# A change to a kernel

A Trainium2 kernel in raw Bass. Each change is traced through the code before it is run; then its result is given, and at the end why.

## The inputs

From the reference program:

~~~python
kernel_name = 'mk_decoder_preln_d1_seqx_r4_a5c9f9'
~~~

The reference program's inputs, by name, type and shape:

~~~text
x: float32 [16, 256, 256]
ctx_1024: float32 [16, 256, 256]
L0_attn_w_qkv: float32 [256, 768]
L0_attn_w_out: float32 [256, 256]
L0_attn_b_out: float32 [256]
L0_xattn_ln_media_w: float32 [256]
L0_xattn_ln_media_b: float32 [256]
L0_xattn_ln_lat_w: float32 [256]
L0_xattn_ln_lat_b: float32 [256]
L0_xattn_Wq: float32 [256, 512]
L0_xattn_Wk: float32 [256, 512]
L0_xattn_Wv: float32 [256, 512]
L0_xattn_Wout: float32 [512, 256]
L0_ffn_Wm: float32 [256, 256]
L0_ffn_bm: float32 [256]
L0_ffn_expert_emb: float32 [32, 16]
L0_ffn_W1: float32 [16, 32, 128]
L0_ffn_b1: float32 [16, 128]
L0_ffn_W2: float32 [16, 128, 32]
L0_ffn_b2: float32 [16, 32]
L0_ffn_Wo: float32 [256, 256]
L0_ffn_bo: float32 [256]
~~~

## The kernel

This version passes the check below. Parts that the changes do not touch are left out, as marked.

~~~python
from contextlib import ExitStack
import numpy as np
import concourse.bass as bass
from concourse import mybir
F32 = mybir.dt.float32
F16 = mybir.dt.float16
ALU = mybir.AluOpType
ACT = mybir.ActivationFunctionType
AX = mybir.AxisListType.X
P = 128
B, S, D = 16, 256, 256
TILES = B * S // P
QT = S // P
EPS = 1e-5
H1, DH1 = 16, 16
H2, DH2 = 8, 64
INNER = H2 * DH2
KV = 2 * S
HF, HD, E, I = 8, 32, 16, 128
CH = 512
CHUNKS = B * S // CH
CT_ = CH // P
class Count:
    def __init__(self, sem, credit):
        self.sem, self.credit = sem, credit
    def at(self, n):
        return n + self.credit
class Env:
    def __init__(self, nc, name):
        self.nc, self.name, self.ctx = nc, name, ExitStack()
    def __enter__(self):
        self.ctx.__enter__()
        return self
    def __exit__(self, *a):
        return self.ctx.__exit__(*a)
    def sb(self, name, shape, dt=F32):
        return self.ctx.enter_context(self.nc.sbuf_tensor(f"{self.name}_{name}", shape, dt))
    def psum(self, name, banks=1):
        shape = [P, 512] if banks == 1 else [P, banks, 512]
        return self.ctx.enter_context(self.nc.psum_tensor(f"{self.name}_ps_{name}", shape, F32))
    def sem(self, name, credit=0):
        return Count(self.ctx.enter_context(self.nc.semaphore(f"{self.name}_{name}")), credit)
    def block(self):
        return self.ctx.enter_context(self.nc.Block())
def ln_statistics(nc, dve, env, x, n, mean_var, done, at=0):
    raw = env.sb(f"ln_raw{at}", [P, n, 6])
    for t in range(n):
        nc.vector.bn_stats(raw[:, t, :], x(t)).then_inc(done.sem, 1)
    for t in range(n):
        dve.wait_ge(done.sem, done.at(at + t + 1))
        nc.vector.bn_aggr(mean_var[:, t, :], raw[:, t, :]).then_inc(done.sem, 1)
def refine_rsqrt(nc, dve, rstd, var, tmp, step, at):
    nc.vector.reciprocal(rstd, rstd).then_inc(step.sem, 1)
    dve.wait_ge(step.sem, at + 1)
    nc.vector.tensor_tensor(tmp, rstd, rstd, ALU.mult).then_inc(step.sem, 1)
    dve.wait_ge(step.sem, at + 2)
    nc.vector.tensor_tensor(tmp, tmp, var, ALU.mult).then_inc(step.sem, 1)
    dve.wait_ge(step.sem, at + 3)
    nc.vector.tensor_scalar(tmp, tmp, -0.5, 1.5, ALU.mult, ALU.add).then_inc(step.sem, 1)
    dve.wait_ge(step.sem, at + 4)
    nc.vector.tensor_tensor(rstd, rstd, tmp, ALU.mult).then_inc(step.sem, 1)
    dve.wait_ge(step.sem, at + 5)
    return at + 5
W_SCALE = 256.0
A_SCALE = 16.0
PROJECTED = 1.0 / (A_SCALE * W_SCALE)
Q_SCALE = K_SCALE = 16.0
S_SCALE = DH1 ** -0.5 / (Q_SCALE * K_SCALE)
def self_attention(nc, X, C, ident, x_raw, c_raw, qk_parts, x_in, context, ident_in, w_qkv, w_out, b_out, rope):
    PAIRS = H1 // 2
    HP = PAIRS // 2
    with Env(nc, "p1") as env:
        wf = env.sb("wf", [P, 2, 5 * D])
        wh = env.sb("wh", [P, 2, 5 * D], F16)
        wl = env.sb("wl", [P, 2, 5 * D], F16)
        wout = env.sb("wout", [P, 2, D])
        bout = env.sb("bout", [P, QT, D])
        cs = env.sb("cs", [P, 2 * S])
        mv = env.sb("mv", [P, TILES, 2])
        var = env.sb("var", [P, TILES])
        rstd = env.sb("rstd", [P, TILES])
        ntmp = env.sb("ntmp", [P, TILES])
        xn = env.sb("xn", [P, QT, D])
        xh = env.sb("xh", [P, 2, S], F16)
        xl = env.sb("xl", [P, 2, S], F16)
        rt = env.sb("rt", [P, 2, 2 * S])
        qkf = env.sb("qkf", [P, 2, S])
        parts = env.sb("parts", [P, 2, 2, S], F16)
        qs = env.sb("qs", [96, PAIRS, S], F16)
        ks = env.sb("ks", [96, PAIRS, 2, S], F16)
        v = env.sb("v", [P, QT, H1, 2 * DH1])
        prob = env.sb("prob", [P, 2, QT, 2, S])
        smax = env.sb("smax", [P, 2, QT, 2])
        nmax = env.sb("nmax", [P, 2, QT, 2])
        pT = env.sb("pT", [P, 8, 2, S])
        oT = env.sb("oT", [P, 4, S])
        rinv = env.sb("rinv", [P, 2 * QT * 4])
        warm = env.sb("warm", [P, 2])
        on = env.sb("on", [P, QT, D])
        onT = env.sb("onT", [P, 2, S])
        res = env.sb("res", [P, QT, D])
        ps_s = [env.psum(f"s{i}") for i in range(2)]
        ps_t = [env.psum(f"t{i}") for i in range(2)]
        ps_o = env.psum("o")
        ps_p = [env.psum(f"p{i}") for i in range(2)]
        ps_m = env.psum("m")
        x_first, x_loaded, w_loaded = env.sem("x_first"), env.sem("x_loaded"), env.sem("w_loaded")
        wf_loaded, filled = env.sem("wf_loaded"), env.sem("filled")
        stats, std_ready, step = env.sem("stats"), env.sem("std_ready"), env.sem("step")
        wh_ready, wl_ready = env.sem("wh_ready"), env.sem("wl_ready")
        wrot_ready, c_loaded = env.sem("wrot_ready"), env.sem("c_loaded")
        xn_ready = env.sem("xn_ready")
        xnT_ps = env.sem("xnT_ps")
        xh_ready = env.sem("xh_ready")
        xT_ready = env.sem("xT_ready")
        qk_ps = env.sem("qk_ps")
        qk_mul = env.sem("qk_mul", 2)
        qk_sum = env.sem("qk_sum", 2)
        hi_ready = env.sem("hi_ready")
        lo_ready = env.sem("lo_ready", 2)
        stored = env.sem("stored", 32)
        q_stacked = env.sem("q_stacked")
        k_stacked = env.sem("k_stacked")
        v_ps = env.sem("v_ps", 1)
        v_ready = env.sem("v_ready", 1)
        s_ps = env.sem("s_ps", 16)
        smax_ready = env.sem("smax_ready")
        nmax_ready = env.sem("nmax_ready")
        exp_done = env.sem("exp_done", 4)
        pT_ps = env.sem("pT_ps", 4)
        pT_act = env.sem("pT_act", 1)
        pT_dve = env.sem("pT_dve", 1)
        o_ps = env.sem("o_ps", 2)
        oT_ready = env.sem("oT_ready", 1)
        o_tok = env.sem("o_tok", 2)
        rinv_ready = env.sem("rinv_ready")
        on_ready = env.sem("on_ready", 3)
        onT_ps = env.sem("onT_ps", 1)
        onT_ready = env.sem("onT_ready")
        out_ps = env.sem("out_ps", 2)
        res_ready = env.sem("res_ready", 1)
        x_done = env.sem("x_done")
        warmed = env.sem("warmed", 1)
        block = env.block()
        W_ALL = 16 * 5
        FIRST = 8
        ROPE_STEP = (1, 2, 5, 6)
        @block.sync
        def _(sp):
            sp.sem_inc(stored.sem, stored.credit)
            xv = x_in.rearrange("b (t p) d -> p (b t) d", p=P)
            sp.dma_start(X[:, 0:FIRST, :], xv[:, 0:FIRST, :]).then_inc(x_first.sem, 16)
            sp.dma_start(wf[:, :, 0:3 * D], w_qkv.rearrange("(k p) n -> p k n", p=P)).then_inc(wf_loaded.sem, 16)
            sp.dma_start(ident[:], ident_in).then_inc(w_loaded.sem, 16)
            sp.dma_start(cs[:], rope).then_inc(w_loaded.sem, 16)
            for n in range(FIRST, TILES, FIRST):
                sp.dma_start(X[:, n:n + FIRST, :], xv[:, n:n + FIRST, :]).then_inc(x_loaded.sem, 16)
            sp.dma_start(wout[:], w_out.rearrange("(k p) n -> p k n", p=P)).then_inc(w_loaded.sem, 16)
            for t in range(QT):
                sp.dma_start(bout[:, t, :], b_out.rearrange("(a n) -> a n", a=1).broadcast_to([P, D])
                             ).then_inc(w_loaded.sem, 16)
            cv = context.rearrange("b (t p) d -> p (b t) d", p=P)
            for n in range(4):
                sp.dma_start(C[:, 8 * n:8 * n + 8, :], cv[:, 8 * n:8 * n + 8, :]).then_inc(c_loaded.sem, 16)
            sp.wait_ge(filled.sem, 3)
            def stack(b, n):
                half = n // 2
                pairs = slice(HP * half, HP * half + HP)
                sp.wait_ge(lo_ready.sem, lo_ready.at(4 * b + n + 1))
                sp.dma_start(qk_parts[n], parts[:, n % 2, :, :]).then_inc(stored.sem, 16)
                sp.wait_ge(stored.sem, stored.at(16 * (4 * b + n + 1)))
                for r in range(3):
                    if n % 2 == 0:
                        src = qk_parts[n, :, (0, 0, 1)[r], :].rearrange("(u a) s -> a u s", u=HP)
                        sp.dma_start(qs[32 * r:32 * r + 32, pairs, :], src).then_inc(q_stacked.sem, 16)
                    else:
                        src = qk_parts[n, :, (0, 1, 0)[r], :].rearrange("(u h j) s -> h j u s", u=HP, h=2)
                        for hh in range(2):
                            row = 32 * r + DH1 * hh
                            sp.dma_start(ks[row:row + DH1, pairs, hh, :], src[hh]).then_inc(k_stacked.sem, 16)
            with sp.Fori(0, B) as b:
                for n in range(4):
                    stack(b, n)
        @block.vector
        def _(dve):
            for c in (qk_mul, pT_dve, on_ready, res_ready):
                dve.sem_inc(c.sem, c.credit)
            nc.vector.memset(warm[:], 0.0).then_inc(filled.sem, 1)
            nc.vector.memset(v[:], 1.0).then_inc(filled.sem, 1)
            nc.vector.memset(ks[:], 0.0).then_inc(filled.sem, 1)
            def statistics(tiles, at, step_at):
                first, n = tiles.start, len(tiles)
                ln_statistics(nc, dve, env, lambda t: X[:, first + t, :], n, mv[:, first:first + n], stats, at)
                dve.wait_ge(stats.sem, at + 2 * n)
                own = slice(first, first + n)
                nc.vector.tensor_scalar(var[:, own], mv[:, own, 1], EPS, None, ALU.add).then_inc(stats.sem, 1)
                dve.wait_ge(std_ready.sem, 1 + (at > 0))
                refine_rsqrt(nc, dve, rstd[:, own], var[:, own], ntmp[:, own], step, step_at)
            dve.wait_ge(wf_loaded.sem, 16)
            for half in range(2):
                for k in range(2):
                    src = wf[:, k, 0:2 * D].rearrange("p (h j) -> p h j", j=DH1)
                    dst = wf[:, k, 3 * D:].rearrange("p (h j) -> p h j", j=DH1)
                    nc.vector.tensor_copy(dst[:, :, 8 * half:8 * half + 8],
                                          src[:, :, 8 - 8 * half:16 - 8 * half]).then_inc(wrot_ready.sem, 1)
            dve.wait_ge(x_first.sem, 16)
            statistics(range(FIRST), 0, 0)
            def split_weights():
                dve.wait_ge(wh_ready.sem, 1)
                nc.vector.scalar_tensor_tensor(wl[:].rearrange("p k n -> p (k n)"), wf[:].rearrange("p k n -> p (k n)"),
                                               W_SCALE, wh[:].rearrange("p k n -> p (k n)"), ALU.mult, ALU.subtract
                                               ).then_inc(wl_ready.sem, 1)
            def later_stats(b):
                for t in range(QT):
                    nc.vector.bn_stats(x_raw[:, bass.ds(QT * b + t, 1), :].rearrange("p a s -> p (a s)"),
                                       X[:, bass.ds(QT * b + t, 1), :].rearrange("p a d -> p (a d)"))
            def context_stats(b):
                for t in range(QT):
                    nc.vector.bn_stats(c_raw[:, bass.ds(QT * b + t, 1), :].rearrange("p a s -> p (a s)"),
                                       C[:, bass.ds(QT * b + t, 1), :].rearrange("p a d -> p (a d)"))
            def normalise(b):
                if not isinstance(b, int) or b > 0:
                    dve.wait_ge(xnT_ps.sem, xnT_ps.at(b))
                for t in range(QT):
                    nc.vector.tensor_scalar(xn[:, t, :], X[:, bass.ds(QT * b + t, 1), :].rearrange("p a d -> p (a d)"),
                                            mv[:, bass.ds(QT * b + t, 1), 0:1].rearrange("p a d -> p (a d)"),
                                            rstd[:, bass.ds(QT * b + t, 1)],
                                            ALU.subtract, ALU.mult).then_inc(xn_ready.sem, 1)
            def rope_mul(b, n):
                dve.wait_ge(qk_ps.sem, qk_ps.at(4 * b + n + 1))
                dve.wait_ge(qk_sum.sem, qk_sum.at(4 * b + n - 1))
                nc.vector.tensor_tensor(rt[:, n % 2, :], ps_p[n % 2][:], cs[:], ALU.mult).then_inc(qk_mul.sem, 1)
            def low_x(b):
                dve.wait_ge(xh_ready.sem, xh_ready.at(b + 1))
                nc.vector.scalar_tensor_tensor(xl[:].rearrange("p k s -> p (k s)"), ps_m[:], A_SCALE,
                                               xh[:].rearrange("p k s -> p (k s)"), ALU.mult, ALU.subtract
                                               ).then_inc(xT_ready.sem, 1)
            def maxima(b, u):
                for qt in range(QT):
                    dve.wait_ge(s_ps.sem, s_ps.at(16 * b + 2 * u + qt + 1))
                    nc.vector.tensor_reduce(smax[:, u % 2, qt, :], ps_s[qt][:].rearrange("p (h k) -> p h k", h=2),
                                            AX, ALU.max).then_inc(smax_ready.sem, 1)
                    dve.wait_ge(smax_ready.sem, smax_ready.at(16 * b + 2 * u + qt + 1))
                    nc.vector.tensor_scalar(nmax[:, u % 2, qt, :], smax[:, u % 2, qt, :], -S_SCALE, None, ALU.mult
                                            ).then_inc(nmax_ready.sem, 1)
            def evacuate_pT(b, u):
                h = 2 * u + 1
                dve.wait_ge(pT_ps.sem, pT_ps.at(16 * b + h + 1))
                dve.wait_ge(o_ps.sem, o_ps.at(4 * b + h // 4 - 1))
                nc.vector.tensor_copy(pT[:, h % 8, :, :], ps_t[1][:].rearrange("p (k q) -> p k q", k=2)
                                      ).then_inc(pT_dve.sem, 1)
            def over_sums(b, a):
                dve.wait_ge(o_tok.sem, o_tok.at(2 * b + a + 1))
                blocks = ps_m[:].rearrange("p (r c) -> p r c", c=2 * DH1)
                nc.vector.reciprocal(rinv[:], blocks[:, :, DH1]).then_inc(rinv_ready.sem, 1)
                dve.wait_ge(rinv_ready.sem, rinv_ready.at(2 * b + a + 1))
                dve.wait_ge(onT_ps.sem, onT_ps.at(b))
                for g in range(2):
                    rows = slice(QT * 4 * g, QT * 4 * (g + 1))
                    cols = slice((2 * a + g) * 4 * DH1, (2 * a + g + 1) * 4 * DH1)
                    ins = nc.vector.tensor_tensor(
                        on[:, :, cols].rearrange("p t (h j) -> p t h j", j=DH1),
                        blocks[:, rows, 0:DH1].rearrange("p (t h) j -> p t h j", t=QT),
                        rinv[:, rows].rearrange("p (t h) -> p t h", t=QT).unsqueeze(3).broadcast_to([P, QT, 4, DH1]),
                        ALU.mult)
                ins.then_inc(on_ready.sem, 1)
            def finish(b):
                dve.wait_ge(out_ps.sem, out_ps.at(b + 1))
                nc.vector.tensor_tensor(res[:], ps_m[:].rearrange("p (t d) -> p t d", t=QT), bout[:], ALU.add
                                        ).then_inc(res_ready.sem, 1)
                dve.wait_ge(res_ready.sem, res_ready.at(b + 1))
                nc.vector.tensor_tensor(X[:, bass.ds(QT * b, QT), :], X[:, bass.ds(QT * b, QT), :], res[:],
                                        ALU.add).then_inc(x_done.sem, 1)
            def body(b, before, more, ahead):
                for u in range(PAIRS):
                    maxima(b, u)
                    if u >= 1:
                        evacuate_pT(b, u - 1)
                    elif before:
                        evacuate_pT(b - 1, PAIRS - 1)
                    if more and u == 1:
                        low_x(b + 1)
                    if before and u == 2:
                        over_sums(b - 1, 1)
                    if before and u == 4:
                        finish(b - 1)
                    if more and u in ROPE_STEP:
                        rope_mul(b + 1, ROPE_STEP.index(u))
                    if u == 0:
                        context_stats(b)
                    if u == 3 and ahead:
                        normalise(b + 2)
                    if u == 6:
                        over_sums(b, 0)
                    if before and u == 7:
                        dve.wait_ge(x_done.sem, x_done.at(b))
                        later_stats(b - 1)
            normalise(0)
            split_weights()
            low_x(0)
            dve.wait_ge(w_loaded.sem, W_ALL)
            for n in range(4):
                rope_mul(0, n)
            normalise(1)
            dve.wait_ge(x_loaded.sem, 16 * (TILES // FIRST - 1))
            statistics(range(FIRST, TILES), 2 * FIRST + 1, 5)
            dve.wait_ge(c_loaded.sem, 64)
            body(0, False, True, True)
            with dve.Fori(1, B - 2) as b:
                body(b, True, True, True)
            body(B - 2, True, True, False)
            body(B - 1, True, False, False)
            evacuate_pT(B - 1, PAIRS - 1)
            over_sums(B - 1, 1)
            finish(B - 1)
            dve.wait_ge(x_done.sem, x_done.at(B))
            later_stats(B - 1)
        @block.gpsimd
        def _(pool):
            for c in (qk_sum, lo_ready):
                pool.sem_inc(c.sem, c.credit)
            def rope_add(b, n):
                pool.wait_ge(qk_mul.sem, qk_mul.at(4 * b + n + 1))
                pool.wait_ge(lo_ready.sem, lo_ready.at(4 * b + n - 1))
                nc.gpsimd.tensor_tensor(qkf[:, n % 2, :], rt[:, n % 2, 0:S], rt[:, n % 2, S:2 * S], ALU.add
                                        ).then_inc(qk_sum.sem, 1)
                pool.wait_ge(s_ps.sem, s_ps.at(16 * (b - 1) + 8 * (n // 2) + 8))
                pool.wait_ge(hi_ready.sem, hi_ready.at(4 * b + n + 1))
                nc.gpsimd.tensor_tensor(parts[:, n % 2, 1, :], qkf[:, n % 2, :], parts[:, n % 2, 0, :], ALU.subtract
                                        ).then_inc(lo_ready.sem, 1)
            with pool.Fori(0, B) as b:
                for n in range(4):
                    rope_add(b, n)
        @block.scalar
        def _(act):
            for c in (v_ready, exp_done, pT_act, oT_ready, warmed):
                act.sem_inc(c.sem, c.credit)
            def roots(tiles, at):
                act.wait_ge(stats.sem, at)
                nc.scalar.activation(rstd[:, tiles], var[:, tiles], ACT.Sqrt).then_inc(std_ready.sem, 1)
            act.wait_ge(wrot_ready.sem, 4)
            nc.scalar.activation(wh[:], wf[:], ACT.Copy, scale=W_SCALE).then_inc(wh_ready.sem, 1)
            roots(slice(0, FIRST), 2 * FIRST + 1)
            act.wait_ge(filled.sem, 2)
            def high_x(b):
                act.wait_ge(xnT_ps.sem, xnT_ps.at(b + 1))
                act.wait_ge(v_ps.sem, v_ps.at(b))
                nc.scalar.activation(xh[:], ps_m[:].rearrange("p (k s) -> p k s", k=2), ACT.Copy, scale=A_SCALE
                                     ).then_inc(xh_ready.sem, 1)
            def high_part(b, n):
                act.wait_ge(qk_sum.sem, qk_sum.at(4 * b + n + 1))
                act.wait_ge(stored.sem, stored.at(16 * (4 * b + n - 1)))
                nc.scalar.activation(parts[:, n % 2, 0, :], qkf[:, n % 2, :], ACT.Copy).then_inc(hi_ready.sem, 1)
            def evacuate_v(b):
                act.wait_ge(v_ps.sem, v_ps.at(b + 1))
                act.wait_ge(o_ps.sem, o_ps.at(4 * b))
                for t in range(QT):
                    ins = nc.scalar.activation(v[:, t, :, 0:DH1],
                                               ps_p[1][:, t * D:(t + 1) * D].rearrange("p (h j) -> p h j", h=H1), ACT.Copy,
                                               scale=PROJECTED)
                ins.then_inc(v_ready.sem, 1)
            def exponentials(b, u):
                for qt in range(QT):
                    act.wait_ge(nmax_ready.sem, nmax_ready.at(16 * b + 2 * u + qt + 1))
                    act.wait_ge(pT_ps.sem, pT_ps.at(16 * b + 2 * u - 2))
                    for hh in range(2):
                        nc.scalar.activation(prob[:, u % 2, qt, hh, :], ps_s[qt][:, hh * S:(hh + 1) * S], ACT.Exp,
                                             scale=S_SCALE, bias=nmax[:, u % 2, qt, hh:hh + 1]
                                             ).then_inc(exp_done.sem, 1)
            def evacuate_pT(b, u):
                h = 2 * u
                act.wait_ge(pT_ps.sem, pT_ps.at(16 * b + h + 1))
                act.wait_ge(o_ps.sem, o_ps.at(4 * b + h // 4 - 1))
                nc.scalar.activation(pT[:, h % 8, :, :], ps_t[0][:].rearrange("p (k q) -> p k q", k=2),
                                     ACT.Copy).then_inc(pT_act.sem, 1)
            def evacuate_o(b, g):
                act.wait_ge(o_ps.sem, o_ps.at(4 * b + g + 1))
                act.wait_ge(o_tok.sem, o_tok.at(2 * (b - 1) + g // 2 + 1))
                nc.scalar.activation(oT[:, g, :], ps_o[:, 0:S], ACT.Copy).then_inc(oT_ready.sem, 1)
            def evacuate_onT(b):
                act.wait_ge(onT_ps.sem, onT_ps.at(b + 1))
                act.wait_ge(out_ps.sem, out_ps.at(b))
                nc.scalar.activation(onT[:], ps_m[:].rearrange("p (k s) -> p k s", k=2), ACT.Copy
                                     ).then_inc(onT_ready.sem, 1)
            def load_table(b):
                act.wait_ge(warmed.sem, warmed.at(b))
                nc.scalar.activation(warm[:, 1:2], warm[:, 0:1], ACT.Exp).then_inc(warmed.sem, 1)
            def body(b, before, more):
                load_table(b)
                for u in range(PAIRS):
                    exponentials(b, u)
                    if u >= 1:
                        evacuate_pT(b, u - 1)
                    elif before:
                        evacuate_pT(b - 1, PAIRS - 1)
                    if more and u == 0:
                        high_x(b + 1)
                    if before and u == 1:
                        evacuate_o(b - 1, 3)
                    if u == 1:
                        evacuate_v(b)
                    if before and u == 3:
                        evacuate_onT(b - 1)
                    if u in (3, 5, 7):
                        evacuate_o(b, u // 2 - 1)
                    if more and u - 1 in ROPE_STEP:
                        high_part(b + 1, ROPE_STEP.index(u - 1))
            high_x(0)
            for n in range(4):
                high_part(0, n)
            roots(slice(FIRST, TILES), 2 * TILES + 2)
            body(0, False, True)
            with act.Fori(1, B - 1) as b:
                body(b, True, True)
            body(B - 1, True, False)
            evacuate_pT(B - 1, PAIRS - 1)
            evacuate_o(B - 1, 3)
            evacuate_onT(B - 1)
        @block.tensor
        def _(pe):
            for c in (v_ps, s_ps, pT_ps, o_ps, o_tok, onT_ps, out_ps):
                pe.sem_inc(c.sem, c.credit)
            pe.wait_ge(w_loaded.sem, W_ALL)
            def transpose_xn(b):
                pe.wait_ge(xn_ready.sem, xn_ready.at(2 * b + 2))
                pe.wait_ge(on_ready.sem, on_ready.at(2 * b - 3))
                for t in range(QT):
                    for k in range(2):
                        ins = pe.transpose(ps_m[:, k * S + t * P:k * S + (t + 1) * P], xn[:, t, k * P:(k + 1) * P],
                                           ident[:])
                ins.then_inc(xnT_ps.sem, 1)
            def project_qk(b, n):
                pe.wait_ge(qk_mul.sem, qk_mul.at(4 * b + n - 1))
                if n == 0:
                    pe.wait_ge(xT_ready.sem, xT_ready.at(b + 1))
                if n == 1:
                    pe.wait_ge(v_ready.sem, v_ready.at(b))
                col = (n % 2) * D + (n // 2) * P
                for j, first in enumerate((col, 3 * D + col)):
                    for part, (w, x) in enumerate(((wh, xh), (wl, xh), (wh, xl))):
                        for k in range(2):
                            ins = pe.matmul(ps_p[n % 2][:, j * S:(j + 1) * S], w[:, k, first:first + P], x[:, k, :],
                                            start=(part == 0 and k == 0), stop=(part == 2 and k == 1),
                                            skip_group_check=True)
                ins.then_inc(qk_ps.sem, 1)
            def project_v(b):
                pe.wait_ge(qk_mul.sem, qk_mul.at(4 * b + 4))
                for t in range(QT):
                    for part, (w, x) in enumerate(((wh, xh), (wl, xh), (wh, xl))):
                        for k in range(2):
                            ins = pe.matmul(ps_p[1][:, t * D:(t + 1) * D], x[:, k, t * P:(t + 1) * P],
                                            w[:, k, 2 * D:3 * D], start=(part == 0 and k == 0),
                                            stop=(part == 2 and k == 1), skip_group_check=True)
                ins.then_inc(v_ps.sem, 1)
            def scores(b, u, qt):
                half = u // HP
                if u % HP == 0 and qt == 0:
                    pe.wait_ge(q_stacked.sem, q_stacked.at(48 * (2 * b + half + 1)))
                    pe.wait_ge(k_stacked.sem, k_stacked.at(96 * (2 * b + half + 1)))
                pe.wait_ge(exp_done.sem, exp_done.at(32 * b + 4 * u + 2 * qt - 2))
                pe.matmul(ps_s[qt][:], qs[:, u, qt * P:(qt + 1) * P], ks[:, u, :, :].rearrange("p h k -> p (h k)"),
                          start=True, stop=True).then_inc(s_ps.sem, 1)
            def transpose_p(b, u, qt):
                pe.wait_ge(exp_done.sem, exp_done.at(32 * b + 4 * u + 2 * qt + 2))
                for hh in range(2):
                    if qt == 0:
                        read = pT_dve if hh else pT_act
                        pe.wait_ge(read.sem, read.at(8 * b + u))
                    for kt in range(2):
                        ins = pe.transpose(ps_t[hh][:, kt * S + qt * P:kt * S + (qt + 1) * P],
                                           prob[:, u % 2, qt, hh, kt * P:(kt + 1) * P], ident[:])
                    if qt == QT - 1:
                        ins.then_inc(pT_ps.sem, 1)
            def values(b, g):
                if g == 0:
                    pe.wait_ge(v_ready.sem, v_ready.at(b + 1))
                pe.wait_ge(pT_act.sem, pT_act.at(8 * b + 2 * g + 2))
                pe.wait_ge(pT_dve.sem, pT_dve.at(8 * b + 2 * g + 2))
                pe.wait_ge(oT_ready.sem, oT_ready.at(4 * b + g))
                for kt in range(2):
                    for j in range(4):
                        h = 4 * g + j
                        ins = pe.matmul(ps_o[32 * j:32 * j + 32, 0:S], v[:, kt, h, :], pT[:, h % 8, kt, :],
                                        start=(kt == 0), stop=(kt == 1), skip_group_check=True)
                ins.then_inc(o_ps.sem, 1)
            def outputs_to_tokens(b, a):
                pe.wait_ge(oT_ready.sem, oT_ready.at(4 * b + 2 * a + 2))
                if a:
                    pe.wait_ge(xT_ready.sem, xT_ready.at(min(b + 3, B) if isinstance(b, int) else b + 3))
                else:
                    pe.wait_ge(res_ready.sem, res_ready.at(b))
                for g in range(2):
                    for t in range(QT):
                        r = QT * g + t
                        ins = pe.transpose(ps_m[:, r * P:(r + 1) * P], oT[:, 2 * a + g, t * P:(t + 1) * P], ident[:])
                ins.then_inc(o_tok.sem, 1)
            def transpose_on(b):
                pe.wait_ge(on_ready.sem, on_ready.at(2 * b + 2))
                for t in range(QT):
                    for k in range(2):
                        ins = pe.transpose(ps_m[:, k * S + t * P:k * S + (t + 1) * P], on[:, t, k * P:(k + 1) * P],
                                           ident[:])
                ins.then_inc(onT_ps.sem, 1)
            def project_out(b):
                pe.wait_ge(onT_ready.sem, onT_ready.at(b + 1))
                for t in range(QT):
                    for k in range(2):
                        ins = pe.matmul(ps_m[:, t * D:(t + 1) * D], onT[:, k, t * P:(t + 1) * P], wout[:, k, :],
                                        start=(k == 0), stop=(k == 1), skip_group_check=True)
                ins.then_inc(out_ps.sem, 1)
            def body(b, before, more):
                for u in range(PAIRS):
                    for qt in range(QT):
                        scores(b, u, qt)
                        if u >= 1:
                            transpose_p(b, u - 1, qt)
                        elif before:
                            transpose_p(b - 1, PAIRS - 1, qt)
                    if u == 0:
                        project_v(b)
                    if more and u == 0:
                        transpose_xn(b + 1)
                    if before and u == 1:
                        values(b - 1, 3)
                    if before and u == 2:
                        outputs_to_tokens(b - 1, 1)
                    if before and u == 3:
                        transpose_on(b - 1)
                    if before and u == 4:
                        project_out(b - 1)
                    if u in (3, 5, 7):
                        values(b, u // 2 - 1)
                    if more and u in ROPE_STEP:
                        project_qk(b + 1, ROPE_STEP.index(u))
                    if u == 6:
                        outputs_to_tokens(b, 0)
            transpose_xn(0)
            pe.wait_ge(wl_ready.sem, 1)
            for n in range(4):
                project_qk(0, n)
            body(0, False, True)
            with pe.Fori(1, B - 1) as b:
                body(b, True, True)
            body(B - 1, True, False)
            for qt in range(QT):
                transpose_p(B - 1, PAIRS - 1, qt)
            values(B - 1, 3)
            outputs_to_tokens(B - 1, 1)
            transpose_on(B - 1)
            project_out(B - 1)
def cross_attention(nc, X, C, ident, x_raw, c_raw, media_w, media_b, lat_w, lat_b, Wq, Wk, Wv, Wout):
    PAIRS = H2 // 2
    S_SCALE2 = DH2 ** -0.5 / (Q_SCALE * K_SCALE)
    KT = KV // P
    with Env(nc, "p2") as env:
        wf = env.sb("wf", [P, 3, 2, INNER])
        wh = env.sb("wh", [P, 3, 2, INNER], F16)
        wl = env.sb("wl", [P, 3, 2, INNER], F16)
        wout = env.sb("wout", [P, PAIRS, D])
        affine = env.sb("affine", [P, 2, 2, 2])
        affine_s = env.sb("affine_s", [P, 2, 2, 2])
        warm = env.sb("warm", [P, 2])
        mv = env.sb("mv", [P, 2, TILES, 2])
        var = env.sb("var", [P, 2 * TILES])
        rstd = env.sb("rstd", [P, 2 * TILES])
        var2 = env.sb("var2", [P, TILES])
        rstd2 = env.sb("rstd2", [P, TILES])
        ntmp = env.sb("ntmp", [P, 2 * TILES])
        xn = env.sb("xn", [P, 2, QT, D])
        kvT = env.sb("kvT", [P, 2, KV])
        kvh = env.sb("kvh", [P, 2, KV], F16)
        kvl = env.sb("kvl", [P, 2, KV], F16)
        qp = env.sb("qp", [P, PAIRS, 2, S], F16)
        kp = env.sb("kp", [P, PAIRS, 2, KV], F16)
        qs = env.sb("qs", [P, H2, S], F16)
        ks = env.sb("ks", [P, H2, 2, KV], F16)
        v = env.sb("v", [P, KT, INNER])
        prob = env.sb("prob", [P, 2, QT, KV])
        smax = env.sb("smax", [P, 2, QT])
        nmax = env.sb("nmax", [P, 2, QT])
        rsum = env.sb("rsum", [P, 2, QT])
        rinv = env.sb("rinv", [P, 2, QT])
        pT = env.sb("pT", [P, 4, KT, S])
        oT = env.sb("oT", [P, PAIRS, S])
        ps_s = [env.psum(f"s{i}") for i in range(2)]
        ps_t = [env.psum(f"t{i}") for i in range(2)]
        ps_o = env.psum("o")
        ps_p = [env.psum(f"p{i}") for i in range(2)]
        ps_m = env.psum("m")
        loaded, zeroed = env.sem("loaded"), env.sem("zeroed")
        stats, std_ready, step = env.sem("stats"), env.sem("std_ready"), env.sem("step")
        xn_ready = env.sem("xn_ready")
        xnT_ps = env.sem("xnT_ps")
        kvT_ready = env.sem("kvT_ready", 2)
        kvh_ready = env.sem("kvh_ready")
        kvl_ready = env.sem("kvl_ready")
        q_ps = env.sem("q_ps")
        q_high = env.sem("q_high")
        q_low = env.sem("q_low", 1)
        k_ps = env.sem("k_ps")
        k_high = env.sem("k_high")
        k_low = env.sem("k_low", 1)
        stacked = [env.sem(f"stacked{g}", 128) for g in range(2)]
        v_ps = env.sem("v_ps", 4)
        v_ready = env.sem("v_ready", 1)
        smax_ready = env.sem("smax_ready")
        w_high, w_low = env.sem("w_high"), env.sem("w_low")
        warmed = env.sem("warmed", 1)
        s_ps = env.sem("s_ps", 16)
        nmax_ready = env.sem("nmax_ready")
        exp_done = env.sem("exp_done", 2)
        inv_ready = env.sem("inv_ready")
        prob_ready = env.sem("prob_ready")
        pT_ps = env.sem("pT_ps", 4)
        pT_act = env.sem("pT_act", 1)
        pT_dve = env.sem("pT_dve", 1)
        o_ps = env.sem("o_ps", 2)
        oT_ready = env.sem("oT_ready", 1)
        out_ps = env.sem("out_ps", 1)
        x_done = env.sem("x_done", 2)
        block = env.block()
        LOADS = 16 * 12
        QK_STEPS = (3, 5, 6, 7)
        @block.sync
        def _(sp):
            for c in stacked:
                sp.sem_inc(c.sem, c.credit)
            for w, src in ((wf[:, 0], Wq), (wf[:, 1], Wk), (wf[:, 2], Wv), (wout[:], Wout)):
                sp.dma_start(w, src.rearrange("(k p) n -> p k n", p=P)).then_inc(loaded.sem, 16)
            for n, src in enumerate((media_w, media_b, lat_w, lat_b)):
                for k in range(2):
                    sp.dma_start(affine[:, n // 2, n % 2, k:k + 1],
                                 src[k * P:(k + 1) * P].rearrange("(p a) -> p a", a=1)).then_inc(loaded.sem, 16)
            def stack(b, g):
                sp.wait_ge(k_low.sem, k_low.at(4 * b + 2 * g + 2))
                for hh in range(2):
                    own = slice(DH2 * hh, DH2 * hh + DH2)
                    for r in range(2):
                        rows = slice(DH2 * r, DH2 * r + DH2)
                        to_q = qs[rows, 4 * g:4 * g + 4, :].rearrange("p (j h) s -> p h j s", h=2)[:, hh]
                        to_k = ks[rows, 4 * g:4 * g + 4, :, :].rearrange("p (j h) a s -> p h j (a s)", h=2)[:, hh]
                        sp.dma_start(to_q, qp[own, 2 * g:2 * g + 2, r, :]).then_inc(stacked[g].sem, 16)
                        sp.dma_start(to_k, kp[own, 2 * g:2 * g + 2, :, :].rearrange("p j a s -> p j (a s)")
                                     ).then_inc(stacked[g].sem, 16)
            with sp.Fori(0, B) as b:
                for g in range(2):
                    stack(b, g)
        @block.vector
        def _(dve):
            for c in (pT_dve, x_done, q_low, k_low):
                dve.sem_inc(c.sem, c.credit)
            nc.vector.memset(warm[:], 0.0).then_inc(zeroed.sem, 1)
            for a, raw in enumerate((c_raw, x_raw)):
                for t in range(TILES):
                    nc.vector.bn_aggr(mv[:, a, t, :], raw[:, t, :]).then_inc(stats.sem, 1)
            dve.wait_ge(stats.sem, 2 * TILES)
            nc.vector.tensor_scalar(var[:], mv[:].rearrange("p a t s -> p (a t) s")[:, :, 1], EPS, None, ALU.add
                                    ).then_inc(stats.sem, 1)
            dve.wait_ge(std_ready.sem, 1)
            refine_rsqrt(nc, dve, rstd[:], var[:], ntmp[:], step, 0)
            nc.vector.tensor_tensor(var2[:], rstd[:, TILES:], rstd[:, TILES:], ALU.mult).then_inc(step.sem, 1)
            dve.wait_ge(step.sem, 6)
            nc.vector.tensor_tensor(var2[:], var2[:], mv[:, 1, :, 1], ALU.mult).then_inc(step.sem, 1)
            dve.wait_ge(step.sem, 7)
            nc.vector.tensor_scalar(var2[:], var2[:], EPS, None, ALU.add).then_inc(step.sem, 1)
            dve.wait_ge(std_ready.sem, 2)
            refine_rsqrt(nc, dve, rstd2[:], var2[:], ntmp[:, 0:TILES], step, 8)
            nc.vector.tensor_tensor(rstd[:, TILES:], rstd[:, TILES:], rstd2[:], ALU.mult).then_inc(step.sem, 1)
            dve.wait_ge(step.sem, 14)
            def normalise(b):
                if not isinstance(b, int) or b > 0:
                    dve.wait_ge(xnT_ps.sem, xnT_ps.at(2 * b))
                for a, src in enumerate((C, X)):
                    for t in range(QT):
                        nc.vector.tensor_scalar(
                            xn[:, a, t, :], src[:, bass.ds(QT * b + t, 1), :].rearrange("p a d -> p (a d)"),
                            mv[:, a, bass.ds(QT * b + t, 1), 0:1].rearrange("p a d -> p (a d)"),
                            rstd[:, bass.ds(TILES * a + QT * b + t, 1)],
                            ALU.subtract, ALU.mult).then_inc(xn_ready.sem, 1)
            def low_parts(b, j):
                for ps, high, low, buf, psum, width, scale in (
                        (q_ps, q_high, q_low, qp, ps_p[0], S, Q_SCALE), (k_ps, k_high, k_low, kp, ps_p[1], KV, K_SCALE)):
                    dve.wait_ge(ps.sem, ps.at(4 * b + j + 1))
                    dve.wait_ge(high.sem, high.at(4 * b + j + 1))
                    nc.vector.scalar_tensor_tensor(buf[:, j, 1, :], psum[:, 0:width], PROJECTED * scale, buf[:, j, 0, :],
                                                   ALU.mult, ALU.subtract).then_inc(low.sem, 1)
            def maxima(b, h):
                for qt in range(QT):
                    dve.wait_ge(s_ps.sem, s_ps.at(16 * b + 2 * h + qt + 1))
                    nc.vector.tensor_reduce(smax[:, h % 2, qt:qt + 1], ps_s[qt][:], AX, ALU.max
                                            ).then_inc(smax_ready.sem, 1)
                    dve.wait_ge(smax_ready.sem, smax_ready.at(16 * b + 2 * h + qt + 1))
                    nc.vector.tensor_scalar(nmax[:, h % 2, qt:qt + 1], smax[:, h % 2, qt:qt + 1], -S_SCALE2, None, ALU.mult
                                            ).then_inc(nmax_ready.sem, 1)
            def divide(b, h):
                for qt in range(QT):
                    dve.wait_ge(exp_done.sem, exp_done.at(16 * b + 2 * h + qt + 1))
                    nc.vector.reciprocal(rinv[:, h % 2, qt:qt + 1], rsum[:, h % 2, qt:qt + 1]).then_inc(inv_ready.sem, 1)
                    dve.wait_ge(inv_ready.sem, inv_ready.at(16 * b + 2 * h + qt + 1))
                    nc.vector.tensor_scalar(prob[:, h % 2, qt, :], prob[:, h % 2, qt, :], rinv[:, h % 2, qt:qt + 1],
                                            None, ALU.mult).then_inc(prob_ready.sem, 1)
            def evacuate_pT(b, h):
                dve.wait_ge(pT_ps.sem, pT_ps.at(16 * b + 2 * h + 2))
                dve.wait_ge(o_ps.sem, o_ps.at(4 * b + h // 2 - 1))
                nc.vector.tensor_copy(pT[:, h % 4, 2:4, :], ps_t[1][:].rearrange("p (k q) -> p k q", k=2)
                                      ).then_inc(pT_dve.sem, 1)
            def later_stats(b):
                for t in range(QT):
                    nc.vector.bn_stats(x_raw[:, bass.ds(QT * b + t, 1), :].rearrange("p a s -> p (a s)"),
                                       X[:, bass.ds(QT * b + t, 1), :].rearrange("p a d -> p (a d)"))
            def finish(b):
                dve.wait_ge(out_ps.sem, out_ps.at(b + 1))
                nc.vector.tensor_tensor(X[:, bass.ds(QT * b, QT), :], X[:, bass.ds(QT * b, QT), :],
                                        ps_m[:].rearrange("p (t d) -> p t d", t=QT), ALU.add).then_inc(x_done.sem, 1)
# ... lines 715 to 749 left out
        def _(pool):
            def low_part(b, a):
                cols = slice(a * S, (a + 1) * S)
                pool.wait_ge(kvh_ready.sem, kvh_ready.at(2 * b + a + 1))
                nc.gpsimd.tensor_tensor(kvl[:, :, cols], kvT[:, :, cols], kvh[:, :, cols], ALU.subtract
                                        ).then_inc(kvl_ready.sem, 1)
            with pool.Fori(0, B) as b:
                for a in range(2):
                    low_part(b, a)
# ... lines 759 to 782 left out
            def high_parts(b, j):
                for ps, high, buf, psum, width, scale in ((q_ps, q_high, qp, ps_p[0], S, Q_SCALE),
                                                          (k_ps, k_high, kp, ps_p[1], KV, K_SCALE)):
                    act.wait_ge(ps.sem, ps.at(4 * b + j + 1))
                    act.wait_ge(stacked[j // 2].sem, stacked[j // 2].at(128 * b))
                    nc.scalar.activation(buf[:, j, 0, :], psum[:, 0:width], ACT.Copy, scale=PROJECTED * scale
                                         ).then_inc(high.sem, 1)
            def evacuate_v(b, t):
                act.wait_ge(v_ps.sem, v_ps.at(4 * b + t + 1))
                act.wait_ge(o_ps.sem, o_ps.at(4 * b))
                nc.scalar.activation(v[:, t, :], ps_p[t % 2][:], ACT.Copy, scale=PROJECTED).then_inc(v_ready.sem, 1)
            def exponentials(b, h):
                for qt in range(QT):
                    act.wait_ge(nmax_ready.sem, nmax_ready.at(16 * b + 2 * h + qt + 1))
                    act.wait_ge(pT_ps.sem, pT_ps.at(16 * b + 2 * h - 2))
                    nc.scalar.activation(prob[:, h % 2, qt, :], ps_s[qt][:], ACT.Exp, scale=S_SCALE2, bias=nmax[:, h % 2, qt:qt + 1],
                                         accum_out=rsum[:, h % 2, qt:qt + 1]).then_inc(exp_done.sem, 1)
            def evacuate_pT(b, h):
                act.wait_ge(pT_ps.sem, pT_ps.at(16 * b + 2 * h + 1))
                act.wait_ge(o_ps.sem, o_ps.at(4 * b + h // 2 - 1))
                nc.scalar.activation(pT[:, h % 4, 0:2, :], ps_t[0][:].rearrange("p (k q) -> p k q", k=2),
                                     ACT.Copy).then_inc(pT_act.sem, 1)
            def evacuate_o(b, j):
                act.wait_ge(o_ps.sem, o_ps.at(4 * b + j + 1))
                act.wait_ge(out_ps.sem, out_ps.at(b))
                nc.scalar.activation(oT[:, j, :], ps_o[:, 0:S], ACT.Copy).then_inc(oT_ready.sem, 1)
            def load_table(b):
                act.wait_ge(warmed.sem, warmed.at(b))
                nc.scalar.activation(warm[:, 1:2], warm[:, 0:1], ACT.Exp).then_inc(warmed.sem, 1)
# ... lines 812 to 884 left out
            def scores(b, h, qt):
                if h % 4 == 0 and qt == 0:
                    pe.wait_ge(stacked[h // 4].sem, stacked[h // 4].at(128 * (b + 1)))
                pe.wait_ge(exp_done.sem, exp_done.at(16 * b + 2 * h + qt - 1))
                for part in range(2):
                    ins = pe.matmul(ps_s[qt][:], qs[:, h, qt * P:(qt + 1) * P], ks[:, h, part, :],
                                    start=(part == 0), stop=(part == 1))
                ins.then_inc(s_ps.sem, 1)
            def transpose_p(b, h, qt):
                pe.wait_ge(prob_ready.sem, prob_ready.at(16 * b + 2 * h + qt + 1))
                for kk in range(2):
                    if qt == 0:
                        read = pT_dve if kk else pT_act
                        pe.wait_ge(read.sem, read.at(8 * b + h))
                    for k in range(2):
                        kt = 2 * kk + k
                        ins = pe.transpose(ps_t[kk][:, k * S + qt * P:k * S + (qt + 1) * P],
                                           prob[:, h % 2, qt, kt * P:(kt + 1) * P], ident[:])
                    if qt == QT - 1:
                        ins.then_inc(pT_ps.sem, 1)
# ... lines 905 to 959 left out
H_SCALE = 16.0
def ffn(nc, X, ident, x_raw, h_parts, gates_t, Wm, bm, expert_emb, rank, W1, b1, W2, b2, Wo, bo, fold_in, out):
    G4 = E // 4
    K1 = 3 * HD
    GROUPS = HF * G4
    HIDDEN = HF * E
    G = CT_ * HF
    with Env(nc, "p3") as env:
# ... lines 968 to 1047 left out
        LOADS = 16 * (2 + 2 + 4)
        W_LOADS = 16 * (3 + 1 + 1 + 4 + 1 + 2 + 1)
        TOP = 17
        OUT_STEPS = (15, 16, 17, 18, 20, 21, 22, 23)
# ... lines 1052 to 1073 left out
            def store_h(c):
                for n, (buf, ready, stored) in enumerate(((hi, hi_ready, hi_stored), (lo, lo_ready, lo_stored))):
                    sp.wait_ge(ready.sem, ready.at(2 * c + 2))
                    sp.dma_start(h_parts[n].rearrange("(m p) t -> p m t", p=P)[:, :, bass.ds(CH * c, CH)], buf[:]
                                 ).then_inc(stored.sem, 16)
            def load_h(c, h):
                for r, part in enumerate((0, 1, 0)):
                    if h == 0 and r < 2:
                        stored = (hi_stored, lo_stored)[r]
                        sp.wait_ge(stored.sem, stored.at(16 * (c + 1)))
                    sp.dma_start(hx[HD * r:HD * (r + 1), h, :],
                                 h_parts[part][HD * h:HD * (h + 1), bass.ds(CH * c, CH)]).then_inc(hx_loaded[h].sem, 16)
            def load_gates(c, h):
                sp.wait_ge(pr_ready.sem, pr_ready.at(GROUPS * c + G4 * (h - 1)))
                for j in range(4):
                    src = gates_t.rearrange("(h g j) t -> h j g t", h=HF, j=4)[h, j, :, bass.ds(CH * c, CH)]
                    sp.dma_start(gb[HD * j:HD * (j + 1), h % 2, :, :], src.unsqueeze(0).broadcast_to([HD, G4, CH])
                                 ).then_inc(gb_loaded[h % 2].sem, 16)
            ov = out.rearrange("b (t p) d -> p (b t) d", p=P)
            def store_y(c, n):
                sp.wait_ge(y_ready.sem, y_ready.at(2 * c + n + 1))
                sp.dma_start(ov[:, bass.ds(CT_ * c + 2 * n, 2), :], y[:, n, :, :]).then_inc(y_stored[n].sem, 16)
# ... lines 1096 to 1129 left out
        def _(pool):
            for c in (lo_ready, sum_ready):
                pool.sem_inc(c.sem, c.credit)
            def low_parts(c):
                for m in range(2):
                    pool.wait_ge(hi_ready.sem, hi_ready.at(2 * c + m + 1))
                    pool.wait_ge(lo_stored.sem, lo_stored.at(16 * c))
                    nc.gpsimd.tensor_tensor(lo[:, m, :], hs[:, m, :], hi[:, m, :], ALU.subtract
                                            ).then_inc(lo_ready.sem, 1)
            def add_groups(c, h):
                pool.wait_ge(pr_ready.sem, pr_ready.at(GROUPS * c + G4 * (h + 1)))
                pool.wait_ge(sum_ready.sem, sum_ready.at(8 * c + h))
                nc.gpsimd.tensor_tensor(half[:], pr[:, h % 2, 0:2, :], pr[:, h % 2, 2:4, :], ALU.add
                                        ).then_inc(half_ready.sem, 1)
                pool.wait_ge(half_ready.sem, half_ready.at(8 * c + h + 1))
                pool.wait_ge(c_ps.sem, c_ps.at(2 * c + h // 4 - 1))
                nc.gpsimd.tensor_tensor(sums[:, h, :], half[:, 0, :], half[:, 1, :], ALU.add
                                        ).then_inc(sum_ready.sem, 1)
            def body(c, more):
                for h in range(HF):
                    add_groups(c, h)
                    if more and h == 1:
                        low_parts(c + 1)
            low_parts(0)
            with pool.Fori(0, CHUNKS - 1) as c:
                body(c, True)
            body(CHUNKS - 1, False)
# ... lines 1157 to 1175 left out
            def wide(a):
                return a.unsqueeze(2).broadcast_to([P, G, E])
            def selected(c, n):
                dve.wait_ge(top_step.sem, top_step.at(TOP * c + n))
            def less_maximum(c):
                logits = ps_f[:].rearrange("p (g e) -> p g e", e=E)
                dve.wait_ge(logits_ps.sem, logits_ps.at(c + 1))
                nc.vector.tensor_reduce(top[:], logits, AX, ALU.max).then_inc(top_step.sem, 1)
                selected(c, 1)
                nc.vector.tensor_tensor(w[:], logits, wide(top[:]), ALU.subtract).then_inc(less_max.sem, 1)
# ... lines 1186 to 1215 left out
            def make_gates(c):
                nc.vector.tensor_tensor(eq[:], hot[:, 0], hot[:, 1], ALU.add).then_inc(top_step.sem, 1)
                selected(c, TOP - 1)
                dve.wait_ge(gT_ps.sem, gT_ps.at(c))
                nc.vector.tensor_tensor(gates[:].rearrange("p t (h e) -> p (t h) e", e=E), eq[:], w[:], ALU.mult
                                        ).then_inc(top_step.sem, 1)
                selected(c, TOP)
# ... lines 1223 to 1230 left out
            def evacuate_comb(c, q):
                dve.wait_ge(c_ps.sem, c_ps.at(2 * c + q + 1))
                dve.wait_ge(y_ps.sem, y_ps.at(2 * c))
                nc.vector.tensor_copy(comb[:, q, :], ps_y[:]).then_inc(comb_ready.sem, 1)
# ... lines 1235 to 1307 left out
            def evacuate_xnT(c, k):
                act.wait_ge(xnT_ps.sem, xnT_ps.at(2 * c + k + 1))
                act.wait_ge(h_ps.sem, h_ps.at(2 * c))
                nc.scalar.activation(xnT[:, k, :], ps_f[:], ACT.Copy).then_inc(xnT_ready.sem, 1)
# ... lines 1312 to 1318 left out
            def high_part(c, m):
                act.wait_ge(hs_ready.sem, hs_ready.at(2 * c + m + 1))
                act.wait_ge(hi_stored.sem, hi_stored.at(16 * c))
                nc.scalar.activation(hi[:, m, :], hs[:, m, :], ACT.Copy).then_inc(hi_ready.sem, 1)
            def exponentials(c):
                act.wait_ge(less_max.sem, less_max.at(c + 1))
                nc.scalar.activation(w[:], w[:], ACT.Exp).then_inc(exp_done.sem, 1)
            def evacuate_gates(c):
                act.wait_ge(gT_ps.sem, gT_ps.at(c + 1))
                act.wait_ge(gT_stored.sem, gT_stored.at(16 * c))
                nc.scalar.activation(gT[:], ps_f[:], ACT.Copy).then_inc(gT_ready.sem, 1)
            def store_gates(c):
                act.wait_ge(gT_ready.sem, gT_ready.at(c + 1))
                act.dma_start(gates_t[:, bass.ds(CH * c, CH)], gT[:]).then_inc(gT_stored.sem, 16)
            def gelu(c, i):
                act.wait_ge(u_ps.sem, u_ps.at(HIDDEN * c + i + 1))
                act.wait_ge(e_ps.sem, e_ps.at(GROUPS * c + i // 4 - 1))
                nc.scalar.activation(act_out[:, i % 8, :], ps_u[i % 4][:], ACT.Gelu,
                                     scale=1.0 / (H_SCALE * W_SCALE)).then_inc(gelu_done.sem, 1)
# ... lines 1338 to 1400 left out
            def transpose_gates(c):
                pe.wait_ge(top_step.sem, top_step.at(TOP * c + TOP))
                pe.wait_ge(less_max.sem, less_max.at(c + 1))
                for t in range(CT_):
                    ins = pe.transpose(ps_f[:, t * P:(t + 1) * P], gates[:, t, :], ident[:])
                ins.then_inc(gT_ps.sem, 1)
            def up(c, i):
                h, e = divmod(i, E)
                if e == 0:
                    pe.wait_ge(hx_loaded[h].sem, 48 * (c + 1))
                pe.wait_ge(gelu_done.sem, gelu_done.at(HIDDEN * c + i - 3))
                pe.matmul(ps_u[i % 4][:], w1[:, e, :], hx[:, h, :], start=True, stop=True).then_inc(u_ps.sem, 1)
# ... lines 1413 to 1481 left out
def constants():
# ... lines 1483 to 1488 left out
    return {
# ... lines 1490 to 1492 left out
        "fold_in": np.tile(np.eye(HD, dtype=np.float32), (P // HD, 1)),
    }
def decoder(nc, x, ctx_1024, w_qkv, w_out, b_out, media_w, media_b, lat_w, lat_b, Wq, Wk, Wv, Wout,
            Wm, bm, expert_emb, W1, b1, W2, b2, Wo, bo, ident_in, rope, rank, fold_in, out):
    qk_parts = nc.dram_tensor("qk_parts", [4, P, 2, S], F16).ap()
    h_parts = nc.dram_tensor("h_parts", [2, D, B * S], F16).ap()
    gates_t = nc.dram_tensor("gates_t", [HF * E, B * S], F32).ap()
    with ExitStack() as ctx:
        X, ident, x_raw = (ctx.enter_context(nc.sbuf_tensor(name, shape, F32)) for name, shape in
                           (("X", [P, TILES, D]), ("ident", [P, P]), ("x_raw", [P, TILES, 6])))
        with nc.sbuf_tensor("C", [P, TILES, D], F32) as C, nc.sbuf_tensor("c_raw", [P, TILES, 6], F32) as c_raw:
# ... lines 1504 to 1506 left out
_INS = ["x", "ctx_1024", "L0_attn_w_qkv", "L0_attn_w_out", "L0_attn_b_out",
# ... lines 1508 to 1511 left out
def kernel(**inputs):
# ... lines 1513 to 1516 left out
    for name, a in [(n, inputs[n]) for n in _INS] + list(constants().items()):
        a = np.ascontiguousarray(a)
        arrays[f"in_{name}_dram"] = a
        args.append(nc.dram_tensor(f"in_{name}_dram", a.shape, mybir.dt.from_np(a.dtype), kind="ExternalInput").ap())
    args.append(nc.dram_tensor("out_0_dram", (B, S, D), F32, kind="ExternalOutput").ap())
# ... lines 1522 to 1525 left out
~~~

## The check

Each version is built for the chip and then run in the instruction-level simulator with its race detector on. The run must end, and the outputs must be finite and agree with the reference within bounds. A version can fail by a data race, a semaphore race, a deadlock, NaN or inf, wrong values, a read of memory that it has not written, or a refusal by the build. The simulator fills memory that was never written with NaN and refuses most reads of bytes that still belong to an earlier tile. The race detector takes semaphore waits and drains, with what follows from them, as order. Queue order serves between TensorE's matmuls and transposes, except in the row-tile case below; on another engine it does not order a compute instruction's write after an earlier compute instruction's read, whatever the distance. It also counts as data races, when nothing orders them, two engines on one PSUM bank and 32-partition quadrant, reads included; two matmuls from different row tiles of one tiling mode into one bank and quadrant; and two Pool instructions in which different Q7 cores both read or both write the same 16 partitions, the cores being counted from each operand's start partition. A wait on an engine's compute instruction covers its earlier compute instructions. Most reads of SBUF or PSUM bytes last written under another tensor's name are refused, padding included.

## Change 1, to the kernel above

~~~diff
--- before.py
+++ after.py
@@ -144,7 +144,7 @@
         block = env.block()
         W_ALL = 16 * 5
         FIRST = 8
-        ROPE_STEP = (1, 2, 5, 6)
+        ROPE_STEP = (2, 3, 5, 6)
         @block.sync
         def _(sp):
             sp.sem_inc(stored.sem, stored.credit)
@@ -512,6 +512,7 @@
                 for u in range(PAIRS):
                     for qt in range(QT):
                         scores(b, u, qt)
+                    for qt in range(QT):
                         if u >= 1:
                             transpose_p(b, u - 1, qt)
                         elif before:
~~~

### Trace

1. Hunk 1: `ROPE_STEP` goes from (1, 2, 5, 6) to (2, 3, 5, 6). It sets the step `u` of `project_qk` (PE) and `rope_mul` (DVE), and of `high_part` (ACT, one step later). It touches ps_p[0..1], rt, qkf, parts, qk_ps, qk_mul, qk_sum, hi_ready. Hunk 2: in the PE body both `scores(b, u, qt)` now precede both `transpose_p(b, u - 1, qt)`. It touches ps_s, ps_t, s_ps, pT_ps. No shape or allocation changes.

2. Hunk 1, PE. n=0 and n=1 of batch b+1 move to u=2 and u=3; n=2 and n=3 stay.
 - n=0 waits `xT_ready.at(b + 1)` with its own batch number, that is `low_x(b+1)` at DVE u=1, earlier than before relative to its consumer.
 - n=1 waits `v_ready.at(b)`, so ps_p[1] has been emptied by `evacuate_v` at ACT u=1.
 - Both wait `qk_mul.at(4 * b + n - 1)`, the `rope_mul` two earlier, the last reader of that bank.
 Bank reuse is closed by those waits.

3. Is ps_m disturbed by the later projection? `project_qk` does not write ps_m. `outputs_to_tokens(b-1, 1)` at u=2 waits xT_ready for b+2 counts, which is `low_x(b+1)`, issued at DVE u=1. xh and xl of batch b+1 stay until `high_x(b+2)`, which waits `v_ps.at(b)` for that batch, behind all these projections on PE. Closed.

4. DVE and PE cycle at u=2: DVE runs maxima(2), evacuate_pT(1), `over_sums(b-1,1)`, then `rope_mul(b+1,0)`. PE runs scores(2), transposes(1), `outputs_to_tokens(b-1,1)`, then `project_qk(b+1,0)`. The orders agree. At u=3 PE meets `transpose_on`, which needs `on_ready` from DVE u=2, then `values(b,0)`, then `project_qk(b+1,1)`. `values` needs pT counts 8b+2, evacuated at ACT and DVE u=2. DVE u=3 waits only for PE u=3 work. No cycle.

5. ACT and Pool: `high_part` falls at u=3, 4, 6, 7.
 - n=0 at ACT u=3 follows `evacuate_onT(b-1)` and `evacuate_o(b,0)`; both need PE u=3 work, which needs only ACT u=2 and earlier. PE u=4 `project_out` needs onT_ready, issued before this wait.
 - Pool's subtraction for n=0 waits `s_ps.at(16 * (b - 1) + 8 * (n // 2) + 8)`: for batch b+1 it is 16b+8, scores(b,3,1), at PE u=3. It also needs hi_ready from ACT u=3.
 - n=1's sum follows; ACT u=4 waits for it after exponentials(4), and `rope_mul(b+1,1)` was at DVE u=3. Satisfiable.
 - n=3's sum follows n=2's subtraction, which needs 16b+16, scores(b,7,1), at PE u=7. ACT waits for it after exponentials(7), so those scores have been issued.
 Of Pool's sums, `rope_mul(b+1,3)` at u=6 needs only that of n=1.

6. Do the small buffers keep their guards? rt waits qk_sum two back, qkf waits lo_ready two back, and parts waits stored two back for its high half. Storing and stacking wait lo_ready, which follows the score reads of qs and ks. None depends on the step number. The k_stacked and q_stacked thresholds are likewise unchanged; n=2 still waits for scores(b,7,1), well after n=0's stacking is issued.

7. Hunk 2: can scores(b,u,1) hang before transposes of u-1? It waits `exp_done.at(32*b+4*u+0)` for qt=1, both exponentials of u-1, qt=1. Those wait pT_ps at 16b+2(u-1)-2 = 16b+2u-4, the transposes of u-3, issued at PE step u-2. For u=3 that is count 16b+2, from step 1. No wait reaches the moved transposes.

8. Boundary: u=0 of b≥1 now issues scores(b,0,1) before transposes of (b-1,7). It waits 32b, the exponentials of (b-1,7), which need transposes of (b-1,5), done at PE u=6. The stacked wait was already in scores(b,0,0). For b=0, credit 4 covers counts -2 and 0. After the last body, transposes of (15,7) run in the tail as before.

9. Overwrites: ps_s[1] is written only after its exponentials, which follow the maxima through nmax_ready. prob[u % 2] waits for transposes of u-2. nmax is rewritten after s_ps of u, itself behind exponentials of u-1 and hence u-2. ps_t waits pT_act and pT_dve at 8b+u-1. s_ps and pT_ps still count in the same order. So earlier scores only lengthen the transposes' wait.

10. Weighing: the riskiest new access is the earlier scores(b,u,1) into ps_s[1], closed by its exp_done wait; the riskiest wait is ACT's `high_part(b+1,1)` at u=4, closed by scores(b,3,1) and the u=3 high part. No fault found; the forecast is a pass.

Verdict before the run: it passes the check (chance of passing: 92 in 100).

### Result

The version passed the check.

## Why change 1 passed

A near version deadlocked:

~~~text
DeadlockException: Deadlock detected!
simulate(): machine quiescent with 7 timeline(s) still parked — deadlock:
  Core 0: PL waits for ACT, ACT waits for PL.
  The program has branches, so an instruction said to be still to come may never run.
  Core 0: PL is stuck at I-1039 (TensorTensor, kernel.py:329): p1_hi_ready (Sem119) is 7 and must be >= 8. ACT I-1316 (Activation, kernel.py:353) would add 1, but comes 1 instruction after I-10289, where ACT is stuck; 2 more instructions would add to it.
[cut]
~~~

From that version to this one:

~~~diff
--- before.py
+++ after.py
@@ -145,5 +145,5 @@
         W_ALL = 16 * 5
         FIRST = 8
-        ROPE_STEP = (2, 4, 5, 7)
+        ROPE_STEP = (2, 3, 5, 6)
         @block.sync
         def _(sp):
~~~

The easiest place to break is the end of the step list. `project_qk` and `rope_mul` run at `u in ROPE_STEP`, but ACT runs `high_part` under `if more and u - 1 in ROPE_STEP`, one step later. `PAIRS = H1 // 2` is 8, so `u` ends at 7 and no entry may exceed 6. With (2, 3, 5, 6) the four high parts fall at u = 3, 4, 6 and 7, one `hi_ready` increment for each of Pool's four waits.

The near version's (2, 4, 5, 7) would need u = 8 for the last, so each `body` emits only three. The prologue gives 4 and `body(0)` gives 3, making 7. Pool's n=3 of batch 1 waits `hi_ready.at(4 * b + n + 1)`, which is 8: the message's "is 7 and must be >= 8". Its one coming addition plus "2 more" matches three high parts in the loop body. ACT is likely parked in `high_part(2, 0)`: it needs 9 sums and Pool has made 8.

The deciding rule, that every increment a wait counts must be emitted, comes from the code; the message shows the shortfall. The split loop in the PE body is harmless: `scores(b, u, 1)` waits only for exponentials of u-1, which need transposes of u-3.

On a chip. No chip run of this version is shown, and a pass in the simulator leaves that open.

The trace in hindsight. The forecast was right. Step 5 decided it: it puts the high parts at "u=3, 4, 6, 7" and follows n=3 after exponentials(7), so all four are emitted. It does not state that an entry of 7 would drop one, and step 10 names n=1 as the riskiest wait, whereas the near run broke at n=3.

Step 4 is false in "DVE u=3 waits only for PE u=3 work". `rope_mul(b+1, 1)` at u=3 also waits `qk_sum.at(4 * b + n - 1)`, which for batch b+1 is 4b+4 sums from Pool, the last being n=3 of batch b. That sum precedes the high part at ACT u=7 of the previous body, so the conclusion stands. Step 2 is false for n=1 where it calls "the `rope_mul` two earlier, the last reader of that bank": `project_v(b)` refills ps_p[1] after that `rope_mul`, and the last reader is `evacuate_v(b)`. The `v_ready` wait that step 2 also names covers it. No step rested on left-out lines.

To carry over. When a step table drives several engines and one of them uses a shifted test such as `u - 1 in ROPE_STEP`, check that every entry still falls inside that engine's loop, and count its increments per trip against the waits.
